# A change to a kernel

A Trainium2 kernel in raw Bass for eight cores. Each change is traced through the code before it is run; then its result is given, and at the end why.

## The inputs

From the reference program:

~~~python
kernel_name = 'mk_conv_preact_d2_conv_nchw96_61ad1a'
~~~

The reference program's inputs, by name, type and shape, before any split over the cores:

~~~text
x: float32 [2, 96, 96, 96]
L0_conv_W_in: float32 [96, 384]
L0_conv_b_in: float32 [384]
L0_conv_w_dw: float32 [192, 1, 3, 3]
L0_conv_b_dw: float32 [192]
L0_conv_A_log: float32 [768, 16]
L0_conv_Dp: float32 [768]
L0_conv_W_x: float32 [768, 38]
L0_conv_W_delta: float32 [6, 768]
L0_conv_b_delta: float32 [768]
L0_conv_ln_g: float32 [192]
L0_conv_ln_b: float32 [192]
L0_conv_W_out: float32 [192, 96]
L1_conv_xw: float32 [256, 96]
L1_conv_xb: float32 [256]
L1_conv_bcw: float32 [512, 96]
L1_conv_bcb: float32 [512]
L1_conv_dw: float32 [256, 96]
L1_conv_db: float32 [256]
L1_conv_yw: float32 [256, 256]
L1_conv_yb: float32 [256]
L1_conv_mw: float32 [256, 1024]
L1_conv_mb: float32 [256]
L1_conv_gw: float32 [256, 1024]
L1_conv_gb: float32 [256]
L1_conv_ow: float32 [96, 256]
L1_conv_ob: float32 [96]
~~~

## The kernel

This version passes the check below. Parts that the changes do not touch are left out, as marked.

~~~python
from contextlib import ExitStack
import concourse.bass as bass
from concourse import mybir
F32, F32R = mybir.dt.float32, mybir.dt.float32r
ALU = mybir.AluOpType
ACT = mybir.ActivationFunctionType
C, H, W = 96, 96, 96
L = H * W
D = 192
N = 16
EPS = 1e-5
BATCHES, CORES = 2, 8
QUARTERS = CORES // BATCHES
R4 = 4 * W
NR = L // R4
HH = H // 2
PW = W + 2
XR = 5
XB = (HH + 2) // XR
Z_EARLY = 3
SET_AT = {NR // 2 - 5: 0, NR // 2 - 2: 1}
T = 512
# ... lines 23 to 48 stand in the diff
DIRS = (0, 2, 1, 3)
SW = 2 * R4
NS = L // SW
HRING, CRING = 6, 2
LQ = L // QUARTERS
PIECES = 6
TM = LQ // PIECES
YRING = 3
K_ID, K_REV, K_GM, K_MEAN, K_EPS, K_ONE = 0, 128, 256, 256 + C, 384 + C, 385 + C
K_END = K_ONE + 1
ARENA = 48000
ENGINES = 5
def vmamba_then_s6(nc, x, win, wdw, wdv, v192, wxp, alog, dp, wdel, wout, w1, b1, yw, yb, wt, bm, ow, ob, const, inner,
                   pick, out):
    ctx = ExitStack()
    with ctx:
        def sb(name, shape):
            return ctx.enter_context(nc.sbuf_tensor(name, shape, F32))
        def sem(name):
            return ctx.enter_context(nc.semaphore(name))
        u_d = nc.dram_tensor("u_d", [D, L], F32).ap()
        bc_d = nc.dram_tensor("bc_d", [2, N, T], F32).ap()
        z_d = nc.dram_tensor("z_d", [D, L], F32).ap()
        yf_d = nc.dram_tensor("yf_d", [D, L], F32).ap()
        yb_d = nc.dram_tensor("yb_d", [D, L], F32).ap()
# ... lines 74 to 76 left out
        cst = sb("cst", [128, K_END])
        ident = cst[:, K_ID:K_ID + 128]
        flip = cst[:, K_REV:K_REV + 128]
# ... lines 80 to 84 left out
        wz = sb("wz", [C, D])
        wzs = sb("wzs", [C, D])
        bzs = sb("bzs", [128, 2])
        taps = sb("taps", [128, 2, 9])
        vec = sb("vec", [128, 8])
        wx = sb("wx", [128, 2, 3, XC])
        wdl = sb("wdl", [97, KT * 128])
        aneg = sb("aneg", [128, N * KT])
# ... lines 93 to 99 stand in the diff
        gn = sb("gn", [C, 8])
        b1t = sb("b1t", [128, 8])
        b1s = sb("b1s", [128, 8])
        nb1 = sb("nb1", [128, 2])
        zero = sb("zero", [128, 1])
        ybt = sb("ybt", [128, 2])
        bmt = sb("bmt", [128, 4])
        bmf = sb("bmf", [128, 4])
# ... lines 108 to 111 left out
        def lay(at, sizes):
            out_ = []
            for n in sizes:
                out_.append(arena[:, at:at + n])
                at += n
            assert at <= ARENA, at
            return out_
# ... lines 119 to 131 left out
        (p_mf,) = lay(ARENA - 8 * 512, [8 * 512])
# ... lines 133 to 135 left out
        step = 6 * PW + 4
        at_rows = ARENA - 8 * 512 - 1904
        at_taps = at_rows + 4 * step
        x_rows_hi = [part_at(f"x_rows_hi_{q}", at_rows + q * step, [C + 1, 6, PW]) for q in range(2)]
# ... lines 140 to 160 stand in the diff
        o_rs = o_rs.rearrange("p (q t) -> p q t", q=2)
        o_sq = o_sq.rearrange("p (q j t) -> p q j t", q=2, j=2)
        o_n = o_n.rearrange("p (q j t) -> p q j t", q=N_RING, j=2)
        o_g, o_z = (v.rearrange("p (q j t) -> p q j t", q=q, j=2) for v, q in ((o_g, G_RING), (o_z, LATE_RING)))
        second, l_0 = lay(0, [2 * L, 2 * L])
# ... lines 166 to 183 left out
        m_g, m_p = (v.rearrange("p (j t) -> p j t", j=2) for v in lay(at_tail, [2 * TM, 2 * TM]))
        at_y_hi, at_y_lo = at_tail + 4 * TM, len(late) * PIECE
        y_hi, y_lo = ([part_at(f"y_{i}_{q}", at + q * 2 * PIECE, [128, 2 * NDIR, TM]) for q in range(2)]
                      for i, at in enumerate((at_y_hi, at_y_lo)))
        assert at_y_hi + 4 * PIECE <= ARENA and at_y_lo + 4 * PIECE <= at_first
        c_weights = l_w[:, 3 * LAT:4 * LAT]
        x_hi, x_lo = (part_at(f"x_{i}", at_first + i * PIECE, [C, NDIR, TM]) for i in range(2))
# ... lines 191 to 197 stand in the diff
        weights_in = sem("weights_in")
        merge_parts_in = [sem(f"merge_parts_in_{half}") for half in range(2)]
        norm_weights_in = sem("norm_weights_in")
        image_in = [sem(f"image_in_{half}") for half in range(2)]
# ... lines 202 to 236 left out
        u_in = [sem(f"u_in_{q}") for q in range(2)]
        u_reversed = sem("u_reversed")
# ... lines 239 to 270 stand in the diff
        post_z_in = [sem(f"post_z_in_{q}") for q in range(LATE_RING)]
        post_ways_sum = sem("post_ways_sum")
# ... lines 273 to 318 left out
        def barrier(eng, index):
            eng.drain().then_inc(phase_done, 1)
            eng.wait_ge(phase_done, ENGINES * (index + 1))
        def wait(eng, semaphore, count):
            if count > 0:
                eng.wait_ge(semaphore, count)
        def is_state(g):
            return 0 <= g < NCH * N
        def piece(step, table):
            for m in (step // N + 1, (step + LEAD) // N + 1):
# ... lines 329 to 339 stand in the diff
        def conv_rows(r):
            return p_xp[:, 4 * r:4 * r + 6, :]
        def backward(v, s):
            return v[:, ::-1][:, s * SW:(s + 1) * SW]
        def columns(v, i, width, back=False):
            at = bass.ds(W - width - i * width if back else i * width, width)
# ... lines 346 to 359 left out
        post = [*range(1, NCH - 1), 0, NCH - 1]
# ... lines 361 to 370 left out
        def _(sp):
# ... lines 372 to 403 left out
            def store_set(set_):
# ... lines 405 to 410 left out
                else:
                    for half in range(2):
                        sp.wait_ge(sets_silu, 3 + half)
                        rows = slice(half * HH // 2, (half + 1) * HH // 2)
# ... lines 415 to 433 left out
            for q in range(2):
                sp.wait_ge(z_stored[q], 32 * NCH // 2)
            barrier(sp, 0)
            def load_u(m):
                wait(sp, du_ready, KT * (m - 1))
                wait(sp, xdbl_psum, m - 1)
                u, fwd, bwd = uu[:, m % 2], bass.ds(m * T, T), bass.ds(L - T - m * T, T)
                for to, of in ((u[:, 0, :], u_d[0:128, fwd]), (u[0:64, 1, :], u_d[128:D, fwd]),
                               (u[:, 2, :], u_d[0:128, bwd]), (u[64:128, 3, :], u_d[128:D, bwd])):
                    sp.dma_start(to, of).then_inc(u_in[m % 2], 16)
            def store_b(m):
# ... lines 445 to 460 stand in the diff
            load_u(1)
            store_b(0)
            for c in range(NCH):
                for p in range(N // 2):
                    spread_b(c, p)
                    if p == 0 and c + 2 < NCH:
                        load_u(c + 2)
                if c + 1 < NCH:
# ... lines 469 to 471 left out
            def load_sums(c):
                at, q = bass.ds(post[c] * T, T), in_slot(c)
# ... lines 474 to 485 stand in the diff
            def load_later_sums(c):
                if c:
                    load_sums(c)
            def load_late(c):
                at, late = bass.ds(post[c] * T, T), c % LATE_RING
                wait(sp, post_gated, 2 * (c - LATE_RING + 1))
                sp.dma_start(o_z[:, late, 0, :], z_d[0:128, at]).then_inc(post_z_in[late], 16)
                sp.dma_start(o_z[0:64, late, 1, :], z_d[128:D, at]).then_inc(post_z_in[late], 16)
                sp.dma_start(xr[:, at], x[0, :, at]).then_inc(post_z_in[late], 16)
# ... lines 495 to 515 left out
        def _(pool):
            pool.memset(p_xp, 0.0).then_inc(pads_zeroed, 1)
            pool.wait_ge(taps_high, 1)
            pool.tensor_tensor(taps_lo, p_wa, taps_hi.bitcast(F32), ALU.subtract).then_inc(taps_split, 1)
            for r in range(NR // 2):
                pool.wait_ge(rows_high, r + 1)
                wait(pool, conv_psum, r - 1)
# ... lines 523 to 576 stand in the diff
                for j, n_ in halves:
                    pool.wait_ge(post_scaled, 2 * c + j + 1)
                    norm = o_n[0:n_, c % N_RING, j, :]
                    pool.tensor_tensor(norm, norm, o_z[0:n_, c % LATE_RING, j, :], ALU.mult).then_inc(post_gated, 1)
# ... lines 581 to 588 left out
            def gather(to, rows, column, arrived):
                numbers = bass.IndirectOffsetOnAxis(ap=picked[0:to.shape[0], column:column + 1], axis=0)
                pool.indirect_dma_start(to, None, rows, numbers).then_inc(arrived, 16)
# ... lines 592 to 612 left out
        def _(act):
# ... lines 614 to 630 left out
            def silu_set(set_):
                for half in range(2):
                    act.wait_ge(tap_added, set_ * 18 + 17 + half)
                    rows = p_ac[:, set_, half * HH // 2:(half + 1) * HH // 2, :]
# ... lines 635 to 651 left out
            for r2 in range(NR // 4):
                for q in range(2):
# ... lines 654 to 659 left out
                    act.activation(p_us[:, q, :], bank[q][:, 0:R4], ACT.Silu, bias=vec[:, 6:7]).then_inc(silu_done, 1)
                    if r2 * 2 + q in SET_AT:
                        silu_set(SET_AT[r2 * 2 + q])
            barrier(act, 0)
            def copy_xdbl(m):
# ... lines 665 to 758 stand in the diff
                for j, n_ in halves:
                    act.wait_ge(post_centred, 2 * c + j + 1)
                    act.activation(o_sq[0:n_, c % 2, j, :], o_g[0:n_, c % G_RING, j, :], ACT.Square).then_inc(post_square, 1)
            def one_over_deviation(c):
                act.wait_ge(post_var, c + 1)
                wait(act, post_norm, 2 * (c - 1))
                act.activation(o_rs[:, c % 2, :], bank[2 + c % 2][:, :], ACT.Ln, bias=eps).then_inc(post_ln, 1)
                act.wait_ge(post_ln, c + 1)
                act.activation(o_rs[:, c % 2, :], o_rs[:, c % 2, :], ACT.Exp, scale=-0.5).then_inc(post_rstd, 1)
            def scale_norm(c):
                wait(act, post_out, c - N_RING + 1)
                for j, n_ in halves:
                    act.wait_ge(post_norm, 2 * c + j + 1)
                    act.activation(o_n[0:n_, c % N_RING, j, :], o_g[0:n_, c % G_RING, j, :], ACT.Identity,
                                   bias=vec[0:n_, 4 + j:5 + j], scale=vec[0:n_, 2 + j:3 + j]).then_inc(post_scaled, 1)
# ... lines 774 to 779 left out
            def gates(ct, r):
                i, at = ct * NR + r, slice(r * R4, (r + 1) * R4)
# ... lines 782 to 835 left out
        def _(dve):
# ... lines 837 to 885 left out
            for set_ in range(2):
                dve.wait_ge(projection_copied, XB * (set_ + 1))
                for tap in range(9):
                    for half in range(2):
                        r0, n_ = half * HH // 2, HH // 2
                        rows = p_ac[:, set_, r0:r0 + n_, :]
                        moved = p_x2[:, set_, r0 + tap // 3:r0 + tap // 3 + n_, tap % 3:tap % 3 + W]
                        if tap == 0:
                            dve.tensor_scalar(rows, moved, taps[:, set_, 0:1], None, ALU.mult).then_inc(tap_added, 1)
                        else:
                            dve.wait_ge(tap_added, set_ * 18 + (tap - 1) * 2 + half + 1)
                            dve.scalar_tensor_tensor(rows, moved, taps[:, set_, tap:tap + 1], rows, ALU.mult, ALU.add) \
                                .then_inc(tap_added, 1)
            barrier(dve, 0)
            dve.memset(xd[64:96, :], 0.0)
# ... lines 901 to 979 stand in the diff
                for j, n_ in halves:
                    dve.wait_ge(post_ways_sum, 2 * c + j + 1)
                    dve.scalar_tensor_tensor(o_g[0:n_, c % G_RING, j, :], o_in[0:n_, in_slot(c), 0, j, :], dsum[0:n_, j:j + 1],
                                             o_in[0:n_, in_slot(c), 1, j, :], ALU.mult, ALU.add).then_inc(post_sum, 1)
            def centre(c):
                dve.wait_ge(post_mean, c + 1)
                for j, n_ in halves:
                    g = o_g[0:n_, c % G_RING, j, :]
                    dve.tensor_tensor(g, g, bank[c % 2][0:n_, :], ALU.subtract).then_inc(post_centred, 1)
# ... lines 989 to 1013 left out
            def inputs(ct, r):
                i, at = ct * NR + r, slice(r * R4, (r + 1) * R4)
# ... lines 1016 to 1024 left out
            def scan(ct, d, s):
                n, at = turn_of[ct, d, s], slice(s * SW, (s + 1) * SW)
                before = turn_of[ct, d, s - 1] if s else None
                wait(dve, l1_stored[n % HRING], 16 * (n // HRING))
                wait(dve, l1_scanned, max(n - 1, before + 1 if s else 0))
                start = l_h[:, before % HRING, SW - 1:SW] if s else zero[:, :]
                if d < 2:
                    dve.wait_ge(l1_v, ct * NR + 2 * (s + 1) if d == 0 else (ct + 1) * NR)
                    a, v = ((backward(w, s) if d else w[:, at]) for w in (l_a[ct], l_v[ct]))
                else:
                    c = copy_of[ct, d, s]
                    dve.wait_ge(l1_columns_copied, c + 1)
                    a, v = (l_cp[:, c % CRING, i, ::-1 if d == 3 else 1] for i in ((0, 1) if ct == 0 else (1, 0)))
                dve.tensor_tensor_scan(l_h[:, n % HRING, :], a, v, start, ALU.mult, ALU.add).then_inc(l1_scanned, 1)
# ... lines 1039 to 1101 left out
        def _(pe):
# ... lines 1103 to 1126 left out
            def project_z(c):
                pe.wait_ge(z_bias, 1)
                wait(pe, z_silu, 2 * (c - 1))
                at = slice(c * T, (c + 1) * T)
# ... lines 1131 to 1137 left out
            for i in range(2 * XB):
# ... lines 1139 to 1141 left out
                if i < XB:
                    for half in range(2):
                        at = half * HH + row
                        mm = pe.matmul(bank[2 + i % 2][64 * half:64 * half + 64, 0:XR * PW], p_wi[:, 128:D],
                                       p_xp[:, at:at + XR, :].rearrange("p h w -> p (h w)"), start=True, stop=True)
                else:
                    mm = pe.matmul(bank[2 + i % 2][:, 0:XR * PW], p_wi[:, 0:128],
                                   p_xp[:, HH + row:HH + row + XR, :].rearrange("p h w -> p (h w)"), start=True, stop=True)
                mm.then_inc(projection_psum, 1)
            pe.wait_ge(taps_split, 1)
            pe.wait_ge(merge_bias, 1)
            for r2 in range(NR // 4):
                for q in range(2):
# ... lines 1155 to 1159 left out
                    for tap in range(9):
                        hi, lo = taps_hi[:, tap, :], taps_lo[:, tap, :]
                        xh, xl = (v[q][:, tap // 3:tap // 3 + 4, tap % 3:tap % 3 + W] for v in (x_rows_hi, x_rows_lo))
                        for i, (w, x_) in enumerate(((hi, xh), (hi, xl), (lo, xh))):
# ... lines 1164 to 1267 stand in the diff
                pe.matmul(to, w[0], v[:, 0, :], start=True, stop=False)
                return pe.matmul(to, w[1], v[0:64, 1, :], start=False, stop=True)
            def mean(c):
                pe.wait_ge(post_sum, 2 * (c + 1))
                wait(pe, post_centred, 2 * (c - 1))
                over_channels(bank[c % 2][:, :], ones, o_g[:, c % G_RING]).then_inc(post_mean, 1)
            def variance(c):
                pe.wait_ge(post_square, 2 * (c + 1))
                wait(pe, post_ln, c - 1)
                over_channels(bank[2 + c % 2][:, :], ones, o_sq[:, c % 2]).then_inc(post_var, 1)
            def project_out(c):
                pe.wait_ge(post_gated, 2 * (c + 1))
                wait(pe, x1_ready, c - 1)
                over_channels(bank[4 + c % 2][0:C, :], w_out, o_n[:, c % N_RING]).then_inc(post_out, 1)
# ... lines 1282 to 1285 left out
            def gate_bias():
                for j in range(8):
                    mm = pe.matmul(WB[1][:, j:j + 1], l_w[:, j * 128:(j + 1) * 128], gn[:, 0:1], start=True, stop=True)
# ... lines 1289 to 1353 left out
    order = [g * D + c for g in range(4) for c in range(128)]
    order += [g * D + 128 + c for g in (0, 2, 1, 3) for c in range(64)]
    order = np.array(order)
# ... lines 1357 to 1405 left out
        for piece in range(PIECES):
# ... lines 1407 to 1419 left out
~~~

## The check

Each version is built for the chip and then run in the instruction-level simulator with its race detector on. The run must end, and the outputs must be finite and agree with the reference within bounds. A version can fail by a data race, a semaphore race, a deadlock, NaN or inf, wrong values, a read of memory that it has not written, or a refusal by the build. The simulator fills memory that was never written with NaN and refuses most reads of bytes that still belong to an earlier tile.

## Change 1, to the kernel above

~~~diff
--- before.py
+++ after.py
@@ -23,26 +23,23 @@
 TB = T // 128
 NCH = L // T
 KT = 4 * D // 128
-KD = 4
-ORDER = (4, 5, 0, 1, 2, 3)
+HALF = KT // 2
+PAIRS = KT // 2
 UC = 384
 DTR, B0, C0, XC = 6, 32, 64, 80
 LEAD = 7
-DELTA_AT = {-4: 0, -1: 1, 1: 2, 4: 3, 7: 4, 9: 5}
+DELTA_AT = {2 * k: k for k in range(KT)}
 def later(table, steps):
     return {at + steps: what for at, what in table.items()}
-XDBL_AT, TURN_BC_AT = {-6: 0}, {3: 0}
-ABS_EXP_AT, LOG_AT, REST_AT, DT_AT, DU_AT = (later(DELTA_AT, steps) for steps in (1, 2, 4, 5, 6))
-TURN_AT = {4: 0, 7: 1}
-LAST_AT = 2
-BACK_AT = {6: 0, 9: 1, 11: 2}
+XDBL_AT, TURN_C_AT = {-3: 0}, {-2: 0}
+ABS_EXP_AT, LOG_AT, FINISH_AT, DU_AT = (later(DELTA_AT, steps) for steps in (0, 1, 2, 3))
+Y_OUT_AT = 1
 STEPS = range(-N - LEAD - 1, (NCH + 1) * N)
-EXP_ORDER, SCAN_ORDER = (4, 0, 1, 5, 2, 3), (0, 1, 4, 2, 3, 5)
-EXP_DONE, SCAN_DONE = ({k: order.index(k) + 1 for k in range(KT)} for order in (EXP_ORDER, SCAN_ORDER))
 ADD, SUM, MEAN, CENTRE, SQUARE, VAR, RSTD, NORM, SCALE, GATE, OUT, RESIDUAL = 0, 0, 1, 2, 2, 3, 4, 5, 5, 6, 7, 8
 LATE = GATE - 2
 LAST_LAG = RESIDUAL
 IN_RING, N_RING, G_RING, LATE_RING = 3, 3, 8, 4
+SC_RING = 4
 LAT = 256
 NPASS = LAT // 128
 NDIR = 4
@@ -93,7 +90,7 @@
         dps = sb("dps", [128, 2, 4])
         dsum = sb("dsum", [128, 2])
         carry = sb("carry", [128, N, KT])
-        bct = sb("bct", [128, 2, TB, 2 * N])
+        cct = sb("cct", [128, 2, TB, N])
         wo = sb("wo", [128, 2, C])
         bnst = sb("bnst", [C, NCH * 6])
         mv = sb("mv", [C, 2])
@@ -140,21 +137,15 @@
         x_rows_lo = [part_at(f"x_rows_lo_{q}", at_rows + (2 + q) * step, [C + 1, 6, PW]) for q in range(2)]
         taps_hi, taps_lo = (part_at(f"taps_{i}", at_taps + i * 9 * 128, [C + 1, 9, 128]) for i in range(2))
         assert at_taps + 2 * 9 * 128 <= ARENA
-        (dt, du, dut, duT, dbu, dA, h, bb, dg, sc, yT, uu, xd, ee, ll, qq, ys) = lay(0, [
-            2 * KT * T, 2 * KD * T, 2 * T, 2 * TB * 256, 2 * KD * T, 2 * 2 * T, 2 * KT * T, 4 * T, 2 * T, 2 * UC, 2 * TB * UC,
-            2 * 4 * T, T, 2 * T, 2 * T, 2 * T, 3 * T])
-        dt = dt.rearrange("p (q k t) -> p q k t", q=2, k=KT)
-        du = du.rearrange("p (q k t) -> p q k t", q=2, k=KD)
-        dut = dut.rearrange("p (k t) -> p k t", k=2)
-        duT = duT.rearrange("p (q b d) -> p q b d", q=2, b=TB)
-        dbu = dbu.rearrange("p (q k t) -> p q k t", q=2, k=KD)
-        dA = dA.rearrange("p (q k t) -> p q k t", q=2, k=2)
-        h = h.rearrange("p (q k t) -> p q k t", q=2, k=KT)
+        (dt, du, dbu, h, bb, sc, ee, ww, ll, ys, uu, xd) = lay(0, [
+            2 * KT * T, 2 * KT * T, 2 * KT * T, 2 * KT * T, 4 * T, SC_RING * UC, 2 * T, 2 * T, 2 * T, PAIRS * T,
+            2 * 4 * T, T])
+        dt, du, dbu, h = (v.rearrange("p (q k t) -> p q k t", q=2, k=KT) for v in (dt, du, dbu, h))
         bb = bb.rearrange("p (q i t) -> p q i t", q=2, i=2)
-        dg, sc, ee, ll, qq = (v.rearrange("p (q t) -> p q t", q=2) for v in (dg, sc, ee, ll, qq))
-        yT = yT.rearrange("p (q b c) -> p q b c", q=2, b=TB)
+        sc = sc.rearrange("p (q c) -> p q c", q=SC_RING)
+        ee, ww, ll = (v.rearrange("p (q t) -> p q t", q=2) for v in (ee, ww, ll))
         uu = uu.rearrange("p (q j t) -> p q j t", q=2, j=4)
-        ys = ys.rearrange("p (k t) -> p k t", k=3)
+        ys = ys.rearrange("p (k t) -> p k t", k=PAIRS)
         (o_g, o_sq, o_rs, o_n, o_z, o_in) = lay(L, [
             G_RING * 2 * T, 4 * T, 2 * T, N_RING * 2 * T, LATE_RING * 2 * T, IN_RING * 6 * T])
         o_in = o_in.rearrange("p (q i j t) -> p q i j t", q=IN_RING, i=3, j=2)
@@ -191,7 +182,7 @@
         c_hi, c_lo = (part_at(f"c_{i}", at_first + 2 * PIECE + i * LAT, [C, LAT]) for i in range(2))
         assert 2 * PIECE + 2 * LAT <= WEIGHTS
         bank = [ctx.enter_context(nc.psum_tensor(f"bank{i}", [128, T], F32)) for i in range(8)]
-        P, DA, DB, Y, DELTA, TURN = bank[0:2], bank[2:4], bank[4], bank[5], bank[6], bank[7]
+        P, DA, Y, MIX = bank[0:2], bank[2:4], bank[4:7], bank[7]
         WB = bank[6:8]
         ZP = (bank[4:6], bank[6:8])
         phase_done = sem("phase_done")
@@ -239,32 +230,25 @@
         xdbl_psum = sem("xdbl_psum")
         xdbl_copied = sem("xdbl_copied")
         B_stored = sem("B_stored")
-        BC_turned_psum = sem("BC_turned_psum")
-        BC_turned = sem("BC_turned")
+        C_turned_psum = sem("C_turned_psum")
+        C_turned = sem("C_turned")
         delta_psum = sem("delta_psum")
         abs_done = sem("abs_done")
         exp_neg_done = sem("exp_neg_done")
+        one_plus_exp = sem("one_plus_exp")
         ln_done = sem("ln_done")
-        rounded_one_plus_exp = sem("rounded_one_plus_exp")
-        log_rest_ready = sem("log_rest_ready")
-        softplus_main = sem("softplus_main")
+        softplus_head = sem("softplus_head")
+        softplus_rest = sem("softplus_rest")
         dt_ready = sem("dt_ready")
         du_ready = sem("du_ready")
-        duT_psum = sem("duT_psum")
-        duT_ready = sem("duT_ready")
         B_spread = [sem(f"B_spread_{q}") for q in range(2)]
-        diag_ready = sem("diag_ready")
-        dBu_by_tensor = sem("dBu_by_tensor")
-        dBu_by_pool = sem("dBu_by_pool")
+        dBu_ready = sem("dBu_ready")
         decay_ready = sem("decay_ready")
         scanned = sem("scanned")
         carry_kept = sem("carry_kept")
         h_turned = sem("h_turned")
-        y_added_by_vector = sem("y_added_by_vector")
-        y_scaled_by_scalar = sem("y_scaled_by_scalar")
-        y_added_by_tensor = sem("y_added_by_tensor")
-        y_last_block_copied = sem("y_last_block_copied")
-        y_turned_back = sem("y_turned_back")
+        y_scaled = sem("y_scaled")
+        y_added = sem("y_added")
         y_copied = sem("y_copied")
         y_stored = sem("y_stored")
         post_in = [sem(f"post_in_{q}") for q in range(IN_RING)]
@@ -329,11 +313,11 @@
                 if 0 <= m < NCH and step - (m - 1) * N in table:
                     return m, table[step - (m - 1) * N]
             return None
-        def back(step):
-            c, n = step // N - 1, step % N
-            return (c, BACK_AT[n]) if 0 <= c < NCH and n in BACK_AT else None
         def delta_bank(m, i):
-            return DA[1] if m == 0 and i % 2 else DELTA
+            return DA[1] if m == 0 and i % 2 else MIX
+        def u_of(m, k):
+            u = uu[:, m % 2]
+            return u[:, 2, ::-1] if k in (2, 3) else u[:, k // 4, :]
         def z_with(r):
             rest = NCH - Z_EARLY
             return range(Z_EARLY + rest * r // (NR // 2), Z_EARLY + rest * (r + 1) // (NR // 2))
@@ -445,16 +429,16 @@
                 sp.wait_ge(xdbl_copied, m + 1)
                 sp.dma_start(bc_d[m % 2], xd[B0:B0 + N, :]).then_inc(B_stored, 16)
             def store_y(c):
-                fwd, bwd = bass.ds(c * T, T), bass.ds(L - T - c * T, T)
-                sp.wait_ge(y_copied, 3 * (c + 1))
-                sp.dma_start(yf_d[0:128, fwd], ys[:, 0, :]).then_inc(y_stored, 16)
-                sp.dma_start(yb_d[0:128, bwd], ys[:, 1, :]).then_inc(y_stored, 16)
-                sp.dma_start(yf_d[128:D, fwd], ys[0:64, 2, :]).then_inc(y_stored, 16)
-                sp.dma_start(yb_d[128:D, bwd], ys[64:128, 2, :]).then_inc(y_stored, 16)
+                at = bass.ds(c * T, T)
+                sp.wait_ge(y_copied, PAIRS * (c + 1))
+                sp.dma_start(yf_d[0:128, at], ys[:, 0, :]).then_inc(y_stored, 16)
+                sp.dma_start(yb_d[0:128, at], ys[:, 1, :]).then_inc(y_stored, 16)
+                sp.dma_start(yf_d[128:D, at], ys[0:64, 2, :]).then_inc(y_stored, 16)
+                sp.dma_start(yb_d[128:D, at], ys[64:128, 2, :]).then_inc(y_stored, 16)
             def spread_b(c, p):
                 pair = c * (N // 2) + p
                 sp.wait_ge(B_stored, 16 * (c + 1))
-                wait(sp, dBu_by_pool, 4 * (pair - 1))
+                wait(sp, dBu_ready, 4 * (pair - 1))
                 sp.dma_start(bb[:, pair % 2, :, :], bc_d[c % 2, p * 2:p * 2 + 2, :].unsqueeze(0).broadcast_to([128, 2, T])) \
                     .then_inc(B_spread[pair % 2], 16)
             load_u(0)
@@ -474,12 +458,13 @@
                 wait(sp, post_sum, 2 * (c - IN_RING + 1))
                 if post[c] in (0, NCH - 1):
                     sp.wait_ge(y_stored, 64 * NCH)
-                for i, of in enumerate((u_d, yf_d, yb_d)):
-                    sp.dma_start(o_in[:, q, i, 0, :], of[0:128, at]).then_inc(post_in[q], 16)
-                    sp.dma_start(o_in[0:64, q, i, 1, :], of[128:D, at]).then_inc(post_in[q], 16)
+                back = bass.ds(L - T - post[c] * T, T)
+                for i, (of, where) in enumerate(((u_d, at), (yf_d, at), (yb_d, back))):
+                    sp.dma_start(o_in[:, q, i, 0, :], of[0:128, where]).then_inc(post_in[q], 16)
+                    sp.dma_start(o_in[0:64, q, i, 1, :], of[128:D, where]).then_inc(post_in[q], 16)
             sp.wait_ge(y_stored, 64 * (NCH - 1))
             sp.wait_ge(du_ready, KT * NCH)
-            sp.wait_ge(BC_turned_psum, NCH)
+            sp.wait_ge(xdbl_psum, NCH)
             load_sums(0)
             store_y(NCH - 1)
             barrier(sp, 1)
@@ -523,54 +508,37 @@
                 pool.tensor_tensor(x_rows_lo[r % 2], conv_rows(r), x_rows_hi[r % 2].bitcast(F32), ALU.subtract) \
                     .then_inc(rows_split, 1)
             barrier(pool, 0)
-            def rest_of_log(m, i):
-                if m == 0:
-                    return
-                pool.wait_ge(rounded_one_plus_exp, KT * m + i + 1)
-                pool.tensor_tensor(qq[:, i % 2, :], ee[:, i % 2, :], qq[:, i % 2, :], ALU.subtract).then_inc(log_rest_ready, 1)
-            def finish_dt(m, i):
-                k, q = ORDER[i], m % 2
-                if m == 0:
-                    return
-                pool.wait_ge(log_rest_ready, KT * m + i + 1)
-                pool.wait_ge(softplus_main, KT * m + i + 1)
-                wait(pool, decay_ready, KT * N * (m - 1))
-                pool.tensor_tensor(dt[:, q, k, :], ll[:, i % 2, :], qq[:, i % 2, :], ALU.add).then_inc(dt_ready, 1)
             def times_u(m, i):
-                k, q = ORDER[i], m % 2
-                u = uu[:, q, 2, ::-1] if k in (2, 3) else uu[:, q, k // KD, :]
                 pool.wait_ge(dt_ready, KT * m + i + 1)
-                if k < KD:
-                    wait(pool, dBu_by_pool, 2 * N * (m - 1))
-                else:
-                    wait(pool, duT_psum, 2 * (m - 1) + k - KD + 1)
-                pool.tensor_tensor(du[:, q, k, :] if k < KD else dut[:, k - KD, :], dt[:, q, k, :], u,
-                                   ALU.mult).then_inc(du_ready, 1)
-            def state(c, n):
-                g, pair = c * N + n, c * (N // 2) + n // 2
-                pool.wait_ge(du_ready, KT * (c + 1))
+                wait(pool, dBu_ready, 2 * N * (m - 1))
+                pool.tensor_tensor(du[:, m % 2, i, :], dt[:, m % 2, i, :], u_of(m, i), ALU.mult).then_inc(du_ready, 1)
+            def keep_carry(g):
+                pool.wait_ge(scanned, KT * (g + 1))
+                pool.tensor_copy(carry[:, g % N, :], h[:, g % 2, :, T - 1]).then_inc(carry_kept, 1)
+            def state(g):
+                c, n = divmod(g, N)
+                pair = g // 2
                 if n % 2 == 0:
                     pool.wait_ge(B_spread[pair % 2], 16 * (pair // 2 + 1))
-                b = bb[:, pair % 2, n % 2, :].unsqueeze(1).broadcast_to([128, 2, T])
+                b = bb[:, pair % 2, n % 2, :].unsqueeze(1).broadcast_to([128, HALF, T])
                 for half in range(2):
-                    ks = slice(2 * half, 2 * half + 2)
-                    wait(pool, scanned, KT * (g - 2) + max(SCAN_DONE[2 * half], SCAN_DONE[2 * half + 1]))
-                    pool.tensor_tensor(dbu[:, g % 2, ks, :], du[:, c % 2, ks, :], b, ALU.mult).then_inc(dBu_by_pool, 1)
+                    ks = slice(half * HALF, (half + 1) * HALF)
+                    pool.wait_ge(du_ready, KT * c + (half + 1) * HALF)
+                    wait(pool, scanned, KT * (g - 2) + (half + 1) * HALF)
+                    pool.tensor_tensor(dbu[:, g % 2, ks, :], du[:, c % 2, ks, :], b, ALU.mult).then_inc(dBu_ready, 1)
             for step in STEPS:
-                if is_state(step):
-                    state(*divmod(step, N))
-                if made := piece(step, DT_AT):
-                    finish_dt(*made)
+                if is_state(step - 1):
+                    keep_carry(step - 1)
+                if is_state(step + 1):
+                    state(step + 1)
                 if made := piece(step, DU_AT):
                     times_u(*made)
-                if made := piece(step, REST_AT):
-                    rest_of_log(*made)
             barrier(pool, 1)
             def add_ways(c):
                 q = in_slot(c)
                 pool.wait_ge(post_in[q], 96 * (c // IN_RING + 1))
                 for j, n_ in halves:
-                    forward, backward_ = o_in[0:n_, q, 1, j, :], o_in[0:n_, q, 2, j, :]
+                    forward, backward_ = o_in[0:n_, q, 1, j, :], o_in[0:n_, q, 2, j, ::-1]
                     pool.tensor_tensor(forward, forward, backward_, ALU.add).then_inc(post_ways_sum, 1)
             def gate(c):
                 pool.wait_ge(post_z_in[c % LATE_RING], 48 * (c // LATE_RING + 1))
@@ -665,94 +633,81 @@
                 act.wait_ge(xdbl_psum, m + 1)
                 wait(act, delta_psum, KT * m)
                 wait(act, B_stored, 16 * m)
-                act.copy(xd[0:XC, :], TURN[0:XC, :]).then_inc(xdbl_copied, 1)
+                act.copy(xd[0:XC, :], MIX[0:XC, :]).then_inc(xdbl_copied, 1)
             def reverse_rest(m):
                 act.wait_ge(u_in[m % 2], 64 * (m // 2 + 1))
                 act.copy(uu[64:128, m % 2, 1, :], uu[64:128, m % 2, 3, ::-1]).then_inc(u_reversed, 1)
-            def copy_bc(m):
-                act.wait_ge(BC_turned_psum, m + 1)
-                wait(act, y_added_by_vector, 3 * N * (m - 1))
-                rows = TURN[:, 0:TB * C].rearrange("p (b i n) -> p b i n", b=TB, i=3)[:, :, B0 // 32:C0 // 32 + 1, 0:N]
-                act.copy(bct[:, m % 2, :, :].rearrange("p b (i n) -> p b i n", i=2), rows).then_inc(BC_turned, 1)
+            def copy_c(m):
+                act.wait_ge(C_turned_psum, m + 1)
+                wait(act, y_scaled, TB * N * (m - 1))
+                turned = MIX[:, 0:TB * C].rearrange("p (b n) -> p b n", b=TB)[:, :, C0:C0 + N]
+                act.copy(cct[:, m % 2, :, :], turned).then_inc(C_turned, 1)
             def abs_of_delta(m, i):
                 item = KT * m + i
                 act.wait_ge(delta_psum, item + 1)
-                wait(act, log_rest_ready, item - 1)
+                wait(act, softplus_head, item - 1)
                 act.activation(ee[:, i % 2, :], delta_bank(m, i)[:, :], ACT.Abs).then_inc(abs_done, 1)
             def exp_of_abs(m, i):
-                item = KT * m + i
-                act.wait_ge(abs_done, item + 1)
+                act.wait_ge(abs_done, KT * m + i + 1)
                 act.activation(ee[:, i % 2, :], ee[:, i % 2, :], ACT.Exp, scale=-1.0).then_inc(exp_neg_done, 1)
-            def log_of_exp(m, i):
+            def add_one(m, i):
                 item = KT * m + i
                 act.wait_ge(exp_neg_done, item + 1)
+                wait(act, softplus_rest, item - 1)
+                act.activation(ww[:, i % 2, :], ee[:, i % 2, :], ACT.Copy, bias=1.0).then_inc(one_plus_exp, 1)
+            def log_of_sum(m, i):
+                item = KT * m + i
+                act.wait_ge(one_plus_exp, item + 1)
                 wait(act, dt_ready, item - 1)
-                act.activation(ll[:, i % 2, :], ee[:, i % 2, :], ACT.Ln, bias=1.0).then_inc(ln_done, 1)
-            def copy_dut(m, i):
-                act.wait_ge(duT_psum, 2 * m + i + 1)
-                wait(act, dBu_by_tensor, 2 * N * (m - 1))
-                act.copy(duT[:, m % 2, :, i * 128:(i + 1) * 128], TURN[:, :].rearrange("p (b d) -> p b d", b=TB)) \
-                    .then_inc(duT_ready, 1)
-            def diagonal(g):
-                c, n = divmod(g, N)
-                act.wait_ge(BC_turned, c + 1)
-                wait(act, dBu_by_tensor, 2 * (g - 1))
-                for b in range(TB):
-                    made = act.activation(dg[:, g % 2, b * 128:(b + 1) * 128], ident, ACT.Copy, scale=bct[:, c % 2, b, n:n + 1])
-                made.then_inc(diag_ready, 1)
+                act.activation(ll[:, i % 2, :], ww[:, i % 2, :], ACT.Ln).then_inc(ln_done, 1)
             def decay(g, k):
                 c, n = divmod(g, N)
-                act.wait_ge(dt_ready, KT * (c + 1))
-                if k < KD:
-                    to = DA[k % 2][:, :]
-                    wait(act, scanned, KT * g + SCAN_DONE[k - 2] if k >= 2 else KT * (g - 1) + SCAN_DONE[k + 2])
-                else:
-                    to = dA[:, g % 2, k - KD, :]
-                    wait(act, scanned, KT * (g - 2) + SCAN_DONE[k])
-                act.activation(to, dt[:, c % 2, k, :], ACT.Exp, scale=aneg[:, n * KT + k:n * KT + k + 1]) \
+                act.wait_ge(dt_ready, KT * c + (KT if g == 0 else k + 1))
+                wait(act, scanned, KT * g + k - 1)
+                act.activation(DA[k % 2][:, :], dt[:, c % 2, k, :], ACT.Exp, scale=aneg[:, n * KT + k:n * KT + k + 1]) \
                     .then_inc(decay_ready, 1)
-            def scale_last_block(g):
+            def scale_block(g, b):
                 c, n = divmod(g, N)
-                act.wait_ge(h_turned, TB * (g + 1))
-                wait(act, y_added_by_tensor, g - 1)
-                act.activation(sc[:, g % 2, :], P[1][:, 0:UC], ACT.Copy, scale=bct[:, c % 2, TB - 1, N + n:N + n + 1]) \
-                    .then_inc(y_scaled_by_scalar, 1)
-            def copy_last_block(c):
-                act.wait_ge(y_added_by_tensor, N * (c + 1))
-                wait(act, y_turned_back, 3 * (c - 1))
-                act.copy(yT[:, c % 2, TB - 1, :], Y[:, 0:UC]).then_inc(y_last_block_copied, 1)
+                use = TB * g + b
+                if n == 0:
+                    act.wait_ge(C_turned, c + 1)
+                act.wait_ge(h_turned, use + 1)
+                wait(act, y_added, use - SC_RING + 1)
+                act.activation(sc[:, use % SC_RING, :], P[b % 2][:, 0:UC], ACT.Copy, scale=cct[:, c % 2, b, n:n + 1]) \
+                    .then_inc(y_scaled, 1)
+            def copy_y(c, pair):
+                act.wait_ge(y_added, TB * N * (c + 1))
+                wait(act, y_stored, 64 * c)
+                act.copy(ys[:, pair, :], Y[pair][:, :]).then_inc(y_copied, 1)
             act.preload_act_table_set("natural_log_exp_and_others")
             act.wait_ge(carry_zeroed, 1)
             for g in STEPS:
-                if is_state(g):
-                    decay(g, 2)
-                if made := piece(g, LOG_AT):
-                    log_of_exp(*made)
+                done = g // N - 1 if g % N == Y_OUT_AT and 0 < g // N <= NCH else None
+                for k in range(2, KT):
+                    if is_state(g):
+                        decay(g, k)
+                    if is_state(g - 1):
+                        scale_block(g - 1, k - 2)
+                    if done is not None and k >= 3:
+                        copy_y(done, k - 3)
+                if made := piece(g + 1, XDBL_AT):
+                    reverse_rest(made[0])
+                if made := piece(g - 1, XDBL_AT):
+                    copy_xdbl(made[0])
+                if made := piece(g - 1, TURN_C_AT):
+                    copy_c(made[0])
+                if is_state(g + 1):
+                    decay(g + 1, 0)
                 if made := piece(g, ABS_EXP_AT):
                     abs_of_delta(*made)
-                if is_state(g):
-                    decay(g, 3)
+                if made := piece(g, LOG_AT):
+                    add_one(*made)
+                if is_state(g + 1):
+                    decay(g + 1, 1)
                 if made := piece(g, ABS_EXP_AT):
                     exp_of_abs(*made)
-                if g % N == LAST_AT and 0 < g // N <= NCH:
-                    copy_last_block(g // N - 1)
-                if made := piece(g - 1, XDBL_AT):
-                    copy_xdbl(made[0])
-                if made := piece(g + 1, XDBL_AT):
-                    reverse_rest(made[0])
-                if made := piece(g - 1, TURN_BC_AT):
-                    copy_bc(made[0])
-                if made := piece(g - 1, TURN_AT):
-                    copy_dut(*made)
-                if is_state(g + 1):
-                    diagonal(g + 1)
-                    decay(g + 1, 4)
-                    decay(g + 1, 0)
-                if is_state(g - 1):
-                    scale_last_block(g - 1)
-                if is_state(g + 1):
-                    decay(g + 1, 1)
-                    decay(g + 1, 5)
+                if made := piece(g, LOG_AT):
+                    log_of_sum(*made)
             barrier(act, 1)
             def square(c):
                 wait(act, post_var, c - 1)
@@ -901,79 +856,47 @@
             dve.memset(xd[96:97, :], 1.0)
             dve.memset(carry[:, :, :], 0.0).then_inc(carry_zeroed, 1)
             dve.wait_ge(carry_zeroed, 1)
-            def round_one_plus_exp(m, i):
+            def head_of_softplus(m, i):
+                dve.wait_ge(exp_neg_done, KT * m + i + 1)
+                delta = delta_bank(m, i)[:, :]
+                dve.scalar_tensor_tensor(delta, delta, 0.0, ee[:, i % 2, :], ALU.max, ALU.add).then_inc(softplus_head, 1)
+            def rest_of_softplus(m, i):
                 item = KT * m + i
-                dve.wait_ge(exp_neg_done, item + 1)
-                wait(dve, dt_ready, item - 1)
-                dve.tensor_scalar(qq[:, i % 2, :], ee[:, i % 2, :], 1.0, -1.0, ALU.add, ALU.add) \
-                    .then_inc(rounded_one_plus_exp, 1)
-            def softplus(m, i):
+                dve.wait_ge(one_plus_exp, item + 1)
+                dve.wait_ge(softplus_head, item + 1)
+                delta = delta_bank(m, i)[:, :]
+                dve.scalar_tensor_tensor(delta, ww[:, i % 2, :], -1.0, delta, ALU.add, ALU.subtract).then_inc(softplus_rest, 1)
+            def finish_softplus(m, i):
                 item = KT * m + i
                 dve.wait_ge(ln_done, item + 1)
-                dve.scalar_tensor_tensor(ll[:, i % 2, :], delta_bank(m, i)[:, :], 0.0, ll[:, i % 2, :], ALU.max, ALU.add) \
-                    .then_inc(softplus_main, 1)
-            def finish_first_dt(i):
-                dve.wait_ge(rounded_one_plus_exp, i + 1)
-                dve.tensor_tensor(qq[:, i % 2, :], ee[:, i % 2, :], qq[:, i % 2, :], ALU.subtract).then_inc(log_rest_ready, 1)
-                dve.wait_ge(log_rest_ready, i + 1)
-                dve.wait_ge(softplus_main, i + 1)
-                dve.tensor_tensor(dt[:, 0, ORDER[i], :], ll[:, i % 2, :], qq[:, i % 2, :], ALU.add).then_inc(dt_ready, 1)
+                dve.wait_ge(softplus_rest, item + 1)
+                wait(dve, decay_ready, KT * N * (m - 1))
+                wait(dve, du_ready, KT * (m - 1))
+                dve.tensor_tensor(dt[:, m % 2, i, :], ll[:, i % 2, :], delta_bank(m, i)[:, :], ALU.subtract) \
+                    .then_inc(dt_ready, 1)
             def scan(g, k):
-                c, n = divmod(g, N)
-                dve.wait_ge(decay_ready, KT * g + EXP_DONE[k])
+                n = g % N
+                dve.wait_ge(decay_ready, KT * g + k + 1)
+                dve.wait_ge(dBu_ready, 2 * g + k // HALF + 1)
                 if k == 0:
                     wait(dve, h_turned, TB * (g - 1))
-                    wait(dve, carry_kept, g - N + 1)
-                if k < KD:
-                    dve.wait_ge(dBu_by_pool, 2 * g + k // 2 + 1)
-                    a, b = DA[k % 2][:, :], dbu[:, g % 2, k, :]
-                else:
-                    dve.wait_ge(dBu_by_tensor, 2 * g + k - KD + 1)
-                    a, b = dA[:, g % 2, k - KD, :], DB[:, :]
-                dve.tensor_tensor_scan(h[:, g % 2, k, :], a, b, carry[:, n, k:k + 1], ALU.mult, ALU.add).then_inc(scanned, 1)
-            def keep_carry(g):
-                dve.wait_ge(scanned, KT * (g + 1))
-                dve.tensor_copy(carry[:, g % N, :], h[:, g % 2, :, T - 1]).then_inc(carry_kept, 1)
-            def add_y(g, b):
-                c, n = divmod(g, N)
-                y, cc = yT[:, c % 2, b, :], bct[:, c % 2, b, N + n:N + n + 1]
-                dve.wait_ge(h_turned, TB * g + b + 1)
-                if n == 0:
-                    wait(dve, y_turned_back, 3 * (c - 1))
-                    dve.tensor_scalar(y, P[b % 2][:, 0:UC], cc, None, ALU.mult).then_inc(y_added_by_vector, 1)
-                else:
-                    dve.wait_ge(y_added_by_vector, 3 * (g - 1) + b + 1)
-                    dve.scalar_tensor_tensor(y, P[b % 2][:, 0:UC], cc, y, ALU.mult, ALU.add).then_inc(y_added_by_vector, 1)
-            def copy_y(c, unit):
-                dve.wait_ge(y_turned_back, 3 * c + unit + 1)
-                wait(dve, y_stored, 64 * c)
-                dve.tensor_copy(ys[:, unit, :], TURN[:, :]).then_inc(y_copied, 1)
+                    wait(dve, carry_kept, g - 1)
+                dve.tensor_tensor_scan(h[:, g % 2, k, :], DA[k % 2][:, :], dbu[:, g % 2, k, :], carry[:, n, k:k + 1],
+                                       ALU.mult, ALU.add).then_inc(scanned, 1)
             for g in STEPS:
                 if is_state(g):
                     scan(g, 0)
+                if made := piece(g, FINISH_AT):
+                    finish_softplus(*made)
+                if is_state(g):
                     scan(g, 1)
-                if is_state(g - 1):
-                    keep_carry(g - 1)
-                    add_y(g - 1, 0)
+                if made := piece(g, LOG_AT):
+                    head_of_softplus(*made)
                 if is_state(g):
-                    scan(g, 4)
-                if is_state(g - 1):
-                    add_y(g - 1, 1)
-                if is_state(g):
-                    scan(g, 2)
+                    for k in range(2, KT):
+                        scan(g, k)
                 if made := piece(g, LOG_AT):
-                    softplus(*made)
-                if is_state(g - 1):
-                    add_y(g - 1, 2)
-                if made := piece(g, LOG_AT):
-                    round_one_plus_exp(*made)
-                    if made[0] == 0:
-                        finish_first_dt(made[1])
-                if made := back(g - 1):
-                    copy_y(*made)
-                if is_state(g):
-                    scan(g, 3)
-                    scan(g, 5)
+                    rest_of_softplus(*made)
             barrier(dve, 1)
             def add_input(c):
                 wait(dve, post_scaled, 2 * (c - G_RING + 1))
@@ -1164,104 +1087,61 @@
                             mm = pe.matmul(bank[q][:, 0:R4], w, x_, start=(tap + i == 0), stop=(tap == 8 and i == 2))
                     mm.then_inc(conv_psum, 1)
             barrier(pe, 0)
-            freed = [(phase_done, ENGINES)]
-            def take_turn_bank(until):
-                pe.wait_ge(*freed[0])
-                freed[0] = until
             def xdbl(m):
-                take_turn_bank((xdbl_copied, m + 1))
+                wait(pe, dt_ready, KT * m)
                 pe.wait_ge(u_reversed, m + 1)
-                o, u = TURN[0:XC, :], uu[:, m % 2]
+                o, u = MIX[0:XC, :], uu[:, m % 2]
                 pe.matmul(o, wx[:, 0, 0, :], u[:, 0, :], start=True, stop=False)
                 pe.matmul(o, wx[:, 0, 1, :], u[:, 1, :], start=False, stop=False)
                 pe.matmul(o, wx[:, 0, 2, :], u[:, 2, ::-1], start=False, stop=True).then_inc(xdbl_psum, 1)
-            def turn_bc(m):
-                take_turn_bank((BC_turned, m + 1))
+            def turn_c(m):
+                pe.wait_ge(xdbl_copied, m + 1)
                 for b in range(TB):
-                    mm = pe.transpose(TURN[:, b * C:(b + 1) * C], xd[0:C, b * 128:(b + 1) * 128], cst[0:C, K_ID:K_ID + C])
-                mm.then_inc(BC_turned_psum, 1)
+                    mm = pe.transpose(MIX[:, b * C:(b + 1) * C], xd[0:C, b * 128:(b + 1) * 128], cst[0:C, K_ID:K_ID + C])
+                mm.then_inc(C_turned_psum, 1)
             def delta(m, i):
-                k = ORDER[i]
-                wait(pe, softplus_main, KT * m + i - (1 if m == 0 else 0))
-                pe.wait_ge(xdbl_copied, m + 1)
-                pe.matmul(delta_bank(m, i)[:, :], wdl[:, k * 128:(k + 1) * 128], xd[0:97, :], start=True, stop=True) \
+                pe.wait_ge(C_turned, m + 1)
+                wait(pe, dt_ready, KT * m + i - (1 if m == 0 else 0))
+                pe.matmul(delta_bank(m, i)[:, :], wdl[:, i * 128:(i + 1) * 128], xd[0:97, :], start=True, stop=True) \
                     .then_inc(delta_psum, 1)
-            def turn_du(m, i):
-                take_turn_bank((duT_ready, 2 * m + i + 1))
-                pe.wait_ge(du_ready, KT * m + i + 1)
-                for b in range(TB):
-                    mm = pe.transpose(TURN[:, b * 128:(b + 1) * 128], dut[:, i, b * 128:(b + 1) * 128], ident)
-                mm.then_inc(duT_psum, 1)
-            def times_b(g, i):
-                c = g // N
-                pe.wait_ge(diag_ready, g + 1)
-                pe.wait_ge(duT_ready, 2 * (c + 1))
-                wait(pe, scanned, KT * g + (SCAN_DONE[KD] if i else 0))
-                for b in range(TB):
-                    mm = pe.matmul(DB[:, b * 128:(b + 1) * 128], duT[:, c % 2, b, i * 128:(i + 1) * 128],
-                                   dg[:, g % 2, b * 128:(b + 1) * 128], start=True, stop=True)
-                mm.then_inc(dBu_by_tensor, 1)
+            def turn(to, of, first):
+                return pe.matmul(to, of, ident, start=first, stop=True, is_transpose=True, skip_group_check=True)
             def turn_h(g, b):
                 pe.wait_ge(scanned, KT * (g + 1))
-                if b == 1:
-                    wait(pe, y_scaled_by_scalar, g)
-                else:
-                    wait(pe, y_added_by_vector, (3 * g, 0, 3 * g + 1, 3 * g + 2)[b])
+                wait(pe, y_scaled, TB * g + b - 1)
                 at = slice(b * 128, (b + 1) * 128)
-                def add(col, k, first=False):
-                    return pe.matmul(P[b % 2][:, col:col + 128], h[:, g % 2, k, at], ident, start=first, stop=True,
-                                     is_transpose=True, skip_group_check=True)
-                add(0, 0, True)
-                add(0, 1)
-                add(128, 2)
-                add(128, 3)
-                add(256, 4)
-                add(256, 5).then_inc(h_turned, 1)
-            def add_last_block(g):
+                for k in range(KT):
+                    to = P[b % 2][:, k // 2 * 128:(k // 2 + 1) * 128]
+                    mm = turn(to, h[:, g % 2, k, at], k == 0)
+                mm.then_inc(h_turned, 1)
+            def add_block(g, b):
                 c, n = divmod(g, N)
-                pe.wait_ge(y_scaled_by_scalar, g + 1)
-                if n == 0:
-                    wait(pe, y_last_block_copied, c)
-                pe.matmul(Y[:, 0:UC], ident, sc[:, g % 2, :], start=(n == 0), stop=(n == N - 1)).then_inc(y_added_by_tensor, 1)
-            def turn_back_y(c, unit):
-                take_turn_bank((y_copied, 3 * c + unit + 1))
-                pe.wait_ge(y_last_block_copied, c + 1)
-                pe.wait_ge(y_added_by_vector, 3 * N * (c + 1))
-                for b in range(TB):
-                    y = yT[:, c % 2, b, unit * 128:(unit + 1) * 128]
-                    there, back_ = slice(b * 128, (b + 1) * 128), slice((TB - 1 - b) * 128, (TB - b) * 128)
-                    if unit == 0:
-                        mm = pe.matmul(TURN[:, there], y, ident, start=True, stop=True)
-                    elif unit == 1:
-                        mm = pe.matmul(TURN[:, back_], y, flip, start=True, stop=True)
-                    else:
-                        pe.matmul(TURN[0:64, there], y[:, 0:64], ident, start=True, stop=True)
-                        mm = pe.matmul(TURN[64:128, back_], y[:, 64:128], flip, start=True, stop=True)
-                mm.then_inc(y_turned_back, 1)
+                use = TB * g + b
+                pe.wait_ge(y_scaled, use + 1)
+                for pair in range(PAIRS):
+                    if n == 0 and b == 0:
+                        wait(pe, y_copied, PAIRS * (c - 1) + pair + 1 if c else 0)
+                    mm = turn(Y[pair][:, b * 128:(b + 1) * 128], sc[:, use % SC_RING, pair * 128:(pair + 1) * 128],
+                              n == 0 and b == 0)
+                mm.then_inc(y_added, 1)
             for g in STEPS:
                 if is_state(g - 1):
                     turn_h(g - 1, 0)
-                if is_state(g):
-                    times_b(g, 0)
+                    turn_h(g - 1, 1)
+                if is_state(g - 2):
+                    add_block(g - 2, 2)
+                    add_block(g - 2, 3)
                 if is_state(g - 1):
-                    turn_h(g - 1, 1)
                     turn_h(g - 1, 2)
-                if is_state(g):
-                    times_b(g, 1)
-                if is_state(g - 1):
+                    add_block(g - 1, 0)
                     turn_h(g - 1, 3)
-                if is_state(g - 2):
-                    add_last_block(g - 2)
-                if made := back(g):
-                    turn_back_y(*made)
+                    add_block(g - 1, 1)
                 if made := piece(g, XDBL_AT):
                     xdbl(made[0])
+                if made := piece(g, TURN_C_AT):
+                    turn_c(made[0])
                 if made := piece(g, DELTA_AT):
                     delta(*made)
-                if made := piece(g, TURN_AT):
-                    turn_du(*made)
-                if made := piece(g, TURN_BC_AT):
-                    turn_bc(made[0])
             barrier(pe, 1)
             ones, w_out = (mean192, mean192[0:64, :]), (wo[:, 0, :], wo[0:64, 1, :])
             def over_channels(to, w, v):
~~~

### Trace

**Step 1. Hunks in order.**
- Constants: `KD`, `ORDER`, `SCAN_ORDER` and `BACK_AT` go. `HALF = PAIRS = 3`, `DELTA_AT = {0:0, 2:1, ..., 10:5}`, `Y_OUT_AT = 1` and `SC_RING = 4` arrive.
- `bct` becomes `cct`, holding C only.
- The arena is laid out again: `dt, du, dbu, h, bb, sc, ee, ww, ll, ys, uu, xd`.
- PSUM: `DA` is banks 2-3, `Y` is banks 4-6, `MIX` is bank 7.
- Semaphores: `y_scaled`, `y_added`, `dBu_ready`, `C_turned` and the softplus ones replace older names.
- Helpers: `back` goes, `u_of` arrives.
- SP: `store_y`, `spread_b` and `load_sums` (the backward half is loaded mirrored).
- Pool: `keep_carry`, `times_u` and `state` for all six k; `add_ways` reads `::-1`.
- ACT: `copy_c`, `add_one`, `log_of_sum`, `decay`, `scale_block`, `copy_y` and a new loop order.
- DVE: three softplus parts and `scan`.
- PE: `xdbl`, `turn_c`, `delta`, `turn_h`, `add_block` and a new loop order.

**Step 2. Space and layout.** Columns: 4·6144 = 24576; `bb` 2048; `sc` 1536; `ee`, `ww`, `ll` 3072; `ys` 1536; `uu` 4096; `xd` 512. The sum is 37376, under `ARENA = 48000`. PSUM stays at eight banks.

Does the early `load_sums(0)` land on live data? `o_in` starts at 27648 with slots of 3072, and `uu` is 32768-36864. Slot 2 (33792-36864) falls inside `uu`, freed by `du_ready` and `xdbl_psum`; slot 0 would touch `sc` and `ee`. `in_slot` stands in lines left out, so this stays open. It concerns only the end of the phase.

**Step 3. MIX and the softplus.** `piece` gives m = 0 at steps -16 + key and m = 1 at key. For m = 0: `xdbl` at -19, `copy_xdbl` and `turn_c` at -18, `copy_c` at -17, `delta(0,0)` at -16.

Is MIX reused too early? `turn_c` waits `xdbl_copied`, `delta` waits `C_turned`, and `xdbl(1)` waits `dt_ready` 6. `delta(0,1)` goes to `DA[1]`; `delta(0,2)` waits `dt_ready` 1, so MIX is free of item 0. `decay(0,·)` waits `dt_ready` 6 through `KT if g == 0`, which covers `DA[1]`.

The algebra: head = max(δ,0) + e, rest = (w−1) − head, dt = ln w − rest = ln w + max(δ,0) + e − (w−1). The sign is right. Each link has a wait: `exp_neg_done`, `one_plus_exp` with `softplus_head`, then `ln_done` with `softplus_rest`. Each DVE operation here has at most one PSUM tensor input.

**Step 4. Scan, decay, dBu, carry.** `decay(g,k)` reuses `DA[k%2]`, last read by scan number 6g + k − 2; its wait is `scanned >= 6g + k - 1`, which is that scan done. For k = 0 it is 6g − 1, the scan of (g−1, 4). ACT issues decays in the order (g,2..5), (g+1,0), (g+1,1), so the counter matches `KT * g + k + 1`.

`state(g)` waits `scanned` 6(g−2) + 3 or 6 for slot g%2. `scan(g,0)` waits `h_turned` 4(g−1) and `carry_kept` g−1, freeing `h[g%2]` from state g−2. The carry of state g−16 is older than g−1 keeps, so it is present.

`spread_b` waits `dBu_ready` 4(pair−1), matching two increments per state. These close.

**Step 5. Turning and accumulation bits.** `turn_h` sets start at k = 0 only. The Trainium skill's PSUM page says `first_mm` clears the bits of the whole bank over the written quadrants; k = 2 and k = 4 then overwrite, and k = 1, 3, 5 add. `add_block` starts each `Y[pair]` bank at n = 0, b = 0; b = 1..3 overwrite their own columns, and later n add. The transposes are fp32, and the non-accumulating rule is stated for 1- and 2-byte ones. `P[b%2]` is freed by `y_scaled >= 4g + b - 1`, the scaling of two blocks before.

**Step 6. Does a middle step run through without a cycle? Take g = 5.** PE: `turn_h(4,0)`, `turn_h(4,1)`, `add_block(3,2)`, `add_block(3,3)`, `turn_h(4,2)`, `add_block(4,0)`, `turn_h(4,3)`, `add_block(4,1)`. ACT: `scale_block(4,0..3)` between `decay(5,2..5)`. `turn_h(4,2)` needs `y_scaled` 17, which is `scale_block(4,0)`. `turn_h(4,3)` needs 18, `scale_block(4,1)`. `scale_block(4,3)` needs `y_added >= 16`, reached by `add_block(3,3)`. It advances.

**Step 7. The chunk boundary, g = 17.** In ACT, `done = 17 // 16 - 1 = 0`. The loop body is `decay(g, k)`, then `scale_block(g - 1, k - 2)`, then `copy_y(done, k - 3)`. The ACT order is:
- k = 2: `decay(17,2)`, `scale_block(16,0)`.
- k = 3: `decay(17,3)`, `scale_block(16,1)`, `copy_y(0,0)`.
- k = 4: `decay(17,4)`, `scale_block(16,2)`, `copy_y(0,1)`.
- k = 5: `decay(17,5)`, `scale_block(16,3)`, `copy_y(0,2)`.

The PE order is `turn_h(16,0)`, `turn_h(16,1)`, `add_block(15,2)`, `add_block(15,3)`, `turn_h(16,2)`, `add_block(16,0)`, `turn_h(16,3)`, `add_block(16,1)`.

`copy_y(0,0)` needs `y_added` 64. `add_block(15,3)` makes it 64, so the first two copies run and `y_copied` is 2.

Can `add_block(16,0)` finish? State 16 has n = 0, c = 1, so pair p waits `y_copied >= PAIRS * (c - 1) + pair + 1` = p + 1. Pairs 0 and 1 pass. Pair 2 needs 3, which only `copy_y(0,2)` supplies.

`copy_y(0,2)` stands behind `scale_block(16,3)`. That has use = 67 and waits `h_turned >= 68`. After `turn_h(16,2)` the counter is 67; the 68th increment is from `turn_h(16,3)`, which stands behind `add_block(16,0)` on PE.

So PE waits for `y_copied` 3 and ACT waits for `h_turned` 68, each holding the other's producer in its queue.

**Step 8. Could anything break the cycle?** `h_turned` has one increment per `turn_h`, and `y_copied` one per `copy_y` on ACT. No other printed line raises either. Waits sit in each engine's instruction stream, and the order of both streams is fixed by the Python loops. The skill's tensor engine page allows only LDWEIGHTS to be pulled ahead and keeps matmuls in program order, so `turn_h(16,3)` cannot overtake. `h_turned` starts from zero in this phase, given that the earlier steps count it as 4 per state. The cycle holds on every timing.

**Step 9. Remaining places.** `store_y` waits 3 copies per chunk and yields 64 on `y_stored`; `copy_y(c)` waits 64c. `yb_d` is now in scan order, and `load_sums` takes the mirrored window with `::-1` in `add_ways`; this agrees. `sp.wait_ge(y_stored, 64 * NCH)` covers the end chunks. All of this is downstream of step 17.

**Step 10. Weighing.** The setup steps and states 0 to 15 show no unordered access in the printed lines. At step 17 PE and ACT block each other regardless of timing; DVE, Pool and SP then starve. The open `in_slot` question lies at the last chunk, which is never reached. The forecast is a deadlock at the first chunk boundary.

Verdict before the run: it deadlocks (chance of passing: 3 in 100).

### Result

The version deadlocked.

~~~text
DeadlockException: Deadlock detected!
simulate(): machine quiescent with 25 timeline(s) still parked — deadlock:
  core 0 I-1532: parked on SemWait { wait: SyncWait { sync_type: semaphore, id: 165, ant_name: Some("scanned"), wait_mode: sem_ge_imm, wait_value: Some(102), wait_reg: None }, receive_overhead_ns: 35 }
  core 0 I-16344: parked on SemWait { wait: SyncWait { sync_type: semaphore, id: 164, ant_name: Some("decay_ready"), wait_mode: sem_ge_imm, wait_value: Some(97), wait_reg: None }, receive_overhead_ns: 11 }
  core 0 I-252: parked on SemWait { wait: SyncWait { sync_type: semaphore, id: 163, ant_name: Some("dBu_ready"), wait_mode: sem_ge_imm, wait_value: Some(40), wait_reg: None }, receive_overhead_ns: 0 }
  core 0 I-25367: parked on SemWait { wait: SyncWait { sync_type: semaphore, id: 168, ant_name: Some("y_scaled"), wait_mode: sem_ge_imm, wait_value: Some(61), wait_reg: None }, receive_overhead_ns: 29 }
[cut]
~~~

## Trying a fix

The message, cut after four lines, shows PE in `turn_h(15, 2)` at `y_scaled` 61, DVE in `scan(16, 0)` at `decay_ready` 97, Pool in `keep_carry(16)` at `scanned` 102, SP at `dBu_ready` 40. ACT has finished `scale_block(14, 3)`, so `y_scaled` is 60. In loop step 15 the changed line `piece(g - 1, TURN_C_AT)` runs `copy_c(2)`, whose wait is `TB * N * (m - 1)` = 64. Only ACT's own `scale_block(15, 3)`, one loop step later, reaches 64, and `decay(16, 0)` stands behind `copy_c(2)`. The copy must follow those scalings, since chunk 0 still reads that `cct` slot; the wait must stay. Trace step 7's cycle lies next, at loop step 17: the third `copy_y` must precede `scale_block(16, 3)`.

~~~diff
--- before.py
+++ after.py
@@ -689,11 +689,11 @@
                     if is_state(g - 1):
                         scale_block(g - 1, k - 2)
-                    if done is not None and k >= 3:
-                        copy_y(done, k - 3)
+                    if done is not None and k - 2 < PAIRS:
+                        copy_y(done, k - 2)
                 if made := piece(g + 1, XDBL_AT):
                     reverse_rest(made[0])
                 if made := piece(g - 1, XDBL_AT):
                     copy_xdbl(made[0])
-                if made := piece(g - 1, TURN_C_AT):
+                if made := piece(g - 2, TURN_C_AT):
                     copy_c(made[0])
                 if is_state(g + 1):
~~~

At loop step 16 `copy_c(2)` follows `scale_block(15, 3)` and still precedes `abs_of_delta(2, 0)`, so MIX turns over. At step 17 `copy_y(0, 2)` follows `scale_block(16, 2)`, which needs only `turn_h(16, 2)`, ahead of `add_block(16, 0)` on PE. No count or space changes. The risks are the left-out lines that place `store_y`, for `copy_y(1)`'s wait on `y_stored`, and `in_slot`, plus values in chunks never yet reached. The recounted orders favour a pass. Chance of passing: 82 in 100.

The patched version failed with a data race.

~~~text
RaceCondition: Single-core race (core 0)
WRITE(arena) without proper synchronization with prior op READ(arena) that updates y_stored to 1104, but this WRITE only waited on y_stored >= 1088. Both are SDMA packets (numbered per (queue, engine) ring, over the whole run, in the order their producers registered them): prior is packets on HWDGE queue of SP (qSPDynamicHW) engines 0,1,2,3,4,5,6,7,8,9,10,11,12,13,14,15 (#392 on engine 0); current is packets on HWDGE queue of SP (qSPDynamicHW) engines 0,1,2,3,4,5,6,7,8,9,10,11,12,13,14,15 (#397 on engine 0): the two DMAs spray these bytes over their engines differently (or the simulator does n [cut]
[cut]
~~~

### A second try, on top of the first

The run shows no deadlock: both cycles are gone, and an overlap they hid now shows. The message, cut, sets an arena write that waited for `y_stored` 1088 = 64·17 against a read raising it to 1104, the first DMA of `store_y(17)`, from `ys[:, 0, :]`. Change 1's `lay` moved `ys` to columns 31232-32767, inside `o_in`'s second slot, 30720-33791; before, `ys` was at 37120-38655, past `o_in`'s end, 36864. The write is likely the second DMA of `load_sums(1)`, into `o_in[0:64, 1, 0, 1, :]`. `barrier` does not wait for SP's DMAs. `ys` needs its old columns. `uu` can still cover slot 2, 33792-36863, which `load_sums(0)` writes early; `xd` fits at 31232, with 1280 spare columns before `uu` at 33024.

~~~diff
--- before.py
+++ after.py
@@ -138,7 +138,7 @@
         taps_hi, taps_lo = (part_at(f"taps_{i}", at_taps + i * 9 * 128, [C + 1, 9, 128]) for i in range(2))
         assert at_taps + 2 * 9 * 128 <= ARENA
-        (dt, du, dbu, h, bb, sc, ee, ww, ll, ys, uu, xd) = lay(0, [
-            2 * KT * T, 2 * KT * T, 2 * KT * T, 2 * KT * T, 4 * T, SC_RING * UC, 2 * T, 2 * T, 2 * T, PAIRS * T,
-            2 * 4 * T, T])
+        (dt, du, dbu, h, bb, sc, ee, ww, ll, xd, _, uu, ys) = lay(0, [
+            2 * KT * T, 2 * KT * T, 2 * KT * T, 2 * KT * T, 4 * T, SC_RING * UC, 2 * T, 2 * T, 2 * T, T,
+            5 * T // 2, 2 * 4 * T, PAIRS * T])
         dt, du, dbu, h = (v.rearrange("p (q k t) -> p q k t", q=2, k=KT) for v in (dt, du, dbu, h))
         bb = bb.rearrange("p (q i t) -> p q i t", q=2, i=2)
~~~

The sizes sum to 38656, the old end, and `ys` lies past every `o_in` slot, so the last stores may overlap the loads of the next phase. `uu` at 33024-37119 still contains the early slot, guarded by `du_ready` and `xdbl_psum`. `xd` now lies in slot 1, but its accesses finish before the barrier, and `spread_b` waits for its stores. Left-out slot lines and final values remain the risk; a pass is likely. Chance of passing: 86 in 100.

The patched version passed the check.

The runs confirm both repairs: no deadlock after the first, no race after the second. The patched version was not run on a chip. The patch cures the faults; it gives up one loop step of slack for `copy_c` and 1280 arena columns. The `copy_y` hunk was not tested alone.

"the third `copy_y` must precede `scale_block(16, 3)`" is too strong: PE's order could change instead. "before, `ys` was at 37120-38655" is false: the old sizes before `ys` sum to 40192, so it lay at 40192-41727 and the old end was 41728, not 38656. The patch therefore does not give `ys` its old columns, nor does it need them: 37120-38655 also lies past `o_in`'s end. That slot 2 is the early one, and that `load_sums(1)` makes the racing write, rest on `in_slot`, a left-out line.

## Why change 1 failed

An in-order queue cannot wait for an increment that stands behind it; the code decides this. Before the change `copy_bc` ran for m = 2 at g = 20 and waited on `y_added_by_vector`, which DVE raises. The Trainium skill calls ScalarE's queue strict FIFO, so a chip would hang too.

The cycle at g = 17 follows the same rule across two queues: a copy that frees a bank has to be issued before any operation of its own queue whose input stands behind that bank's next write.

The race has its own rule. A DMA's end is known by its completion count, so bytes that a store may still read may not be reused before it, unless the order within a ring covers them. Within one ring a later write comes after an earlier read, but nothing is ordered across engines. A store from 128 partitions and a load into 64 need not put the same bytes on the same engine. Disjoint columns protected the old `ys`, with no wait.

The trace in hindsight. The deadlock was reached by a wrong cause: steps 7 and 8 decided it, on a cycle the first run never meets.

Step 7: "so the first two copies run" is false; ACT stops at g = 15, so `y_added` cannot reach 64. Step 10: "At step 17 PE and ACT block each other" is false for that run. Step 3 placed `copy_c` for m = 0 but left its `y_scaled` wait untested.

The step 7 cycle is nevertheless a second fault by the code, never run alone. The patched version lacks it: `copy_y(done, k - 2)` puts the third copy before `scale_block(16, 3)`.

Step 2 compared the `o_in` slots with `uu`, `sc` and `ee` for the early load only. It did not compare them with `ys`, which the last stores still read after the barrier; that was the race. `in_slot` rests on left-out lines, and the result does not settle it.

To carry over. When a double-buffered copy is moved earlier and its free-slot wait counts work of the same engine, compute for m = 2 how many increments that engine has issued before the wait. When an arena is laid out again, compare every buffer that a DMA may still read or write with the next phase's buffers.
